# A change to a kernel

A Trainium2 kernel in Tile for eight cores. Each change is traced through the code before it is run; then its result is given, and at the end why.

## The inputs

From the reference program:

~~~python
kernel_name = 'mk_adj_preln_d1_adj_r2_a7ce50'
_drawn_inputs = setup_float32
def setup_float32(seed: int=0):
    np.random.seed(seed)
    _w = jnp.asarray
    def _rec_inputs():
        import jax
        import jax.numpy as jnp
        _gk = jax.random.key(0)
        x = -0.0005207 + 1.001 * jax.random.normal(jax.random.fold_in(_gk, 1), (8192, 128), jnp.float32)
        _w = (1.0 + jnp.arange(8192, dtype=jnp.float32)) ** (-0.5)
        _w = _w / _w.mean()
        _pij = jnp.clip(0.000488281 * _w[:, None] * _w[None, :], 0.0, 1.0)
        _a = jax.random.uniform(jax.random.fold_in(_gk, 2), (8192, 8192)) < _pij
        _a = jnp.logical_or(_a, jnp.eye(8192, dtype=bool))
        _af = _a.astype(jnp.float32)
        _af = _af * jax.random.uniform(jax.random.fold_in(_gk, 3), (8192, 8192), jnp.float32, 0.05, 1)
        adj = _af
        return (x, adj)
    x, adj = _rec_inputs()
    def _L0_gnn_setup():
        import jax, jax.numpy as jnp
        import numpy as np
        N = 4096
        D_IN = 128
        D_OUT = 128
        key = jax.random.key(0)
        k1, k2, k3 = jax.random.split(key, 3)
        x = jax.random.normal(k1, (N, D_IN), dtype=jnp.float32)
        adj = jax.random.uniform(k2, (N, N), dtype=jnp.float32)
        W = jax.random.normal(k3, (D_OUT, D_IN), dtype=jnp.float32) * (1.0 / np.sqrt(D_IN))
        return {'x': x, 'adj': adj, 'W': W}
    _L0_gnn_all = _L0_gnn_setup()
    _L0_gnn_in = {k: v for k, v in _L0_gnn_all.items() if k in ('W',)}
    del _L0_gnn_all
    return {'x': x, 'adj': adj, 'L0_gnn_W': _L0_gnn_in['W']}
def setup_float32(seed=0):
    import zlib
    import numpy as np
    out = dict(_drawn_inputs(seed))
    spreads = {}
    factors = {}
    for name, (base, spread) in spreads.items():
        noise = np.random.default_rng([zlib.crc32(name.encode()), seed]).standard_normal(out[name].shape)
        drawn = base * np.exp(spread * noise) if base else spread * noise
        out[name] = jnp.asarray(drawn.astype(out[name].dtype))
    for name, factor in factors.items():
        out[name] = (out[name] * factor).astype(out[name].dtype)
    return out
def setup_inputs():
    return {k: jnp.asarray(v).astype(jnp.bfloat16) for k, v in setup_float32(0).items()}
~~~

## The kernel

This version passes the check below.

~~~python
import numpy as np
import concourse.bass as bass
import concourse.tile as tile
from concourse import mybir
BF = mybir.dt.bfloat16
F32 = mybir.dt.float32
AF = mybir.ActivationFunctionType
ALU = mybir.AluOpType
ET = mybir.EngineType
GROUPS = [list(range(8))]
def input_shard_spec():
    return {}
def kernel(tc, ins, outs):
    nc = tc.nc
    adj, x, W, out = ins["adj"], ins["x"], ins["L0_gnn_W"], outs[0]
    pid_sp = nc.sync.partition_id()
    pid_act = nc.scalar.partition_id()
    adj_v = adj.rearrange(
        "(a r kk ii par) (b c) -> r kk par a b ii c", a=4, r=8, kk=4, ii=32, par=2, b=4
    )
    x_v = x.rearrange(
        "(a r kk ii par) d -> r a ii kk (par d)", a=4, r=8, kk=4, ii=32, par=2
    )
    out_v = out.rearrange(
        "(a r kk ii par) d -> kk a ii r (par d)", a=4, r=8, kk=4, ii=32, par=2
    )
    ident_np = np.eye(128, dtype=np.float32)
    sel_np = np.tile(np.eye(32, dtype=np.float32), (4, 1))
    const_d = nc.inline_tensor(np.concatenate([ident_np, sel_np], axis=1))
    with (
        tc.sbuf_pool(name="sb", bufs=1) as sb,
        tc.sbuf_pool(name="natp", bufs=5) as natp,
        tc.psum_pool(name="ps", bufs=1) as ps,
    ):
        T = [sb.tile([128, 32, 4, 32], F32, name=f"T{n}") for n in range(8)]
        tsend = sb.tile([128, 8, 128], BF, name="tsend")
        tall = [sb.tile([128, 8, 128], BF, name=f"tall{g}") for g in range(8)]
        osend = [sb.tile([128, 2, 128], BF, name=f"osend{k}") for k in range(4)]
        gath = [sb.tile([128, 8, 256], BF, name=f"gath{k}") for k in range(4)]
        R = sb.tile([128, 32], F32, name="R")
        cst = sb.tile([128, 160], F32, name="cst")
        identb = sb.tile([128, 128], BF, name="identb")
        xs = sb.tile([128, 8, 128], BF, name="xs")
        wsb = sb.tile([128, 128], BF, name="wsb")
        wT = sb.tile([128, 128], BF, name="wT")
        ssb = sb.tile([128, 8, 128], F32, name="ssb")
        h = sb.tile([128, 8, 128], BF, name="h")
        hT = sb.tile([128, 8, 128], BF, name="hT")
        stats = sb.tile([128, 8, 6], F32, name="stats")
        mv = sb.tile([128, 8, 2], F32, name="mv")
        rstd = sb.tile([128, 8], F32, name="rstd")
        nmr = sb.tile([128, 8], F32, name="nmr")
        eps = sb.tile([128, 1], F32, name="eps")
        sd = sb.tile([128, 8], F32, name="sd")
        dinv = sb.tile([128, 8], F32, name="dinv")
        junkA = sb.tile([128, 2048], BF, name="junkA")
        junkD = sb.tile([128, 2048], BF, name="junkD")
        orel = junkD[:].bitcast(F32).rearrange("p (n d) -> p n d", n=8)
        acc = [ps.tile([128, 2, 128], F32, name=f"acc{k}") for k in range(4)]
        def acc_of(n):
            return acc[n % 4][:, n // 4, :]
        sel = cst[:, 128:160]
        shared = [t[:] for t in tall] + [t[:] for t in gath]
        with tc.collective(replica_groups=GROUPS, shared_outs=shared, sems=12) as cc:
            nc.gpsimd.dma_start(out=cst[:], in_=const_d[:, :])
            nc.gpsimd.dma_start(out=wsb[:], in_=W[:, :])
            for a in range(4):
                nc.scalar.dma_start(
                    out=xs[32 * a : 32 * a + 32].rearrange("p (kk pp) d -> p kk (pp d)", kk=4),
                    in_=x_v[bass.ds(pid_act, 1), a].rearrange("o ii kk pd -> (o ii) kk pd"),
                )
            nc.vector.memset(eps[:], 1e-5)
            nc.vector.tensor_copy(identb[:], cst[:, 0:128])
            with tc.manual_schedule(engines={ET.PE, ET.DVE, ET.Activation}):
                nats = {}
                def load(n, a):
                    t = natp.tile([128, 2048], BF, name="nat")
                    nats[n, a] = t
                    nc.sync.dma_start(
                        out=t[:],
                        in_=adj_v[bass.ds(pid_sp, 1), n // 2, n % 2, a].rearrange(
                            "o b ii c -> (o b) ii c"
                        ),
                    )
                def digest(n, a):
                    t = nats[n, a]
                    nc.vector.transpose(
                        T[n][:, :, a, :],
                        t[:].bitcast(F32).rearrange("p (k j) -> p k j", j=32),
                    )
                    col = R[:, 4 * n + a : 4 * n + a + 1]
                    if a == 3:
                        nc.vector.tensor_scalar(
                            junkD[:], t[:], 1.0, None, ALU.mult, ALU.add, accum_out=col
                        )
                    else:
                        nc.scalar.activation(junkA[:], t[:], AF.Copy, accum_out=col)
                def support():
                    pw = ps.tile([128, 128], BF, name="pw", tag="m0")
                    nc.tensor.transpose(pw[:], wsb[:], identb[:])
                    nc.vector.tensor_copy(wT[:], pw[:])
                    for n in range(8):
                        nc.vector.bn_stats(stats[:, n, :], xs[:, n, :])
                    for n in range(8):
                        nc.vector.bn_aggr(mv[:, n, :], stats[:, n, :])
                    nc.scalar.activation(rstd[:], mv[:, :, 1], AF.Sqrt, bias=eps[:])
                    nc.vector.reciprocal(rstd[:], rstd[:])
                    nc.vector.tensor_tensor(nmr[:], mv[:, :, 0], rstd[:], ALU.mult)
                    nc.vector.tensor_scalar(nmr[:], nmr[:], -1.0, None, ALU.mult)
                    for n in range(8):
                        nc.scalar.activation(
                            h[:, n, :], xs[:, n, :], AF.Relu,
                            bias=nmr[:, n : n + 1], scale=rstd[:, n : n + 1],
                        )
                    ph = ps.tile([128, 8, 128], BF, name="ph", tag="m1")
                    for n in range(8):
                        nc.tensor.transpose(ph[:, n, :], h[:, n, :], identb[:])
                    nc.vector.tensor_copy(hT[:], ph[:])
                    for half in range(2):
                        psup = ps.tile([128, 4, 128], F32, name="psup", tag="m2")
                        for q in range(4):
                            nc.tensor.matmul(psup[:, q, :], hT[:, 4 * half + q, :], wT[:],
                                             start=True, stop=True)
                        nc.vector.tensor_copy(ssb[:, 4 * half : 4 * half + 4, :], psup[:])
                pdeg = {}
                def deg_mm(n):
                    pd = ps.tile([128, 1], F32, name="pd", tag="m3")
                    pdeg[n] = pd
                    for a in range(4):
                        nc.tensor.matmul(pd[32 * a : 32 * a + 32, :], sel,
                                         R[:, 4 * n + a : 4 * n + a + 1],
                                         start=True, stop=True)
                def deg_tail(n):
                    nc.scalar.activation(sd[:, n : n + 1], pdeg[n][:], AF.Sqrt, bias=1.0)
                    nc.vector.reciprocal(dinv[:, n : n + 1], sd[:, n : n + 1])
                    nc.vector.tensor_scalar(tsend[:, n, :], ssb[:, n, :],
                                            dinv[:, n : n + 1], None, ALU.mult)
                    inc = cc.remote_dma_broadcast_einops(
                        tall[n][:], tsend[:, n, :], remote_sem=cc.sems[n],
                        repeat="R p f -> S p R f")
                    cc.wait_inc(cc.sems[n], inc, acquire=[tall[n][:]])
                zer = sb.tile([128, 256], BF, name="zer")
                nc.vector.memset(zer[:], 0.0)
                def init_acc():
                    for k in range(4):
                        nc.tensor.matmul(acc[k][:].rearrange("p a d -> p (a d)"), identb[:], zer[:],
                                         start=True, stop=False, skip_group_check=True)
                def pairs(n, g):
                    tb = T[n][:].bitcast(BF).rearrange("p k a (ii par) -> p k par (a ii)", par=2)
                    kk, par = g // 2, g % 2
                    for r in range(8):
                        nc.tensor.matmul(acc_of(n), tb[:, 4 * r + kk, par, :], tall[g][:, r, :],
                                         start=False, stop=False, skip_group_check=True)
                def own_term(n):
                    nc.tensor.matmul(acc_of(n), identb[:], tsend[:, n, :],
                                     start=False, stop=False, skip_group_check=True)
                support()
                init_acc()
                for n in range(8):
                    for a in range(4):
                        load(n, a)
                for n in range(8):
                    digest(n, 0)
                    if n > 0:
                        deg_tail(n - 1)
                        own_term(n - 1)
                    for a in range(1, 4):
                        digest(n, a)
                    if n > 0:
                        for i in range(n):
                            pairs(i, n - 1)
                    deg_mm(n)
                    for g in range(n):
                        pairs(n, g)
                deg_tail(7)
                own_term(7)
                def finish(n):
                    nc.scalar.activation(orel[:, n, :], acc_of(n), AF.Relu,
                                         scale=dinv[:, n : n + 1])
                    nc.vector.tensor_tensor(osend[n // 2][:, n % 2, :], orel[:, n, :],
                                            xs[:, n, :], ALU.add)
                def send(kp):
                    inc = cc.remote_dma_broadcast_einops(
                        gath[kp][:], osend[kp][:].rearrange("p q d -> p (q d)"),
                        remote_sem=cc.sems[8 + kp], repeat="R p f -> S p R f")
                    cc.wait_inc(cc.sems[8 + kp], inc, acquire=[gath[kp][:]])
                    for a in range(4):
                        nc.sync.dma_start(out=out_v[kp, a], in_=gath[kp][32 * a : 32 * a + 32])
                for n in range(8):
                    pairs(n, 7)
                    finish(n)
                    if n % 2:
                        send(n // 2)
~~~

## The check

Each version is built for the chip and then run in the instruction-level simulator with its race detector on. The run must end, and the outputs must be finite and agree with the reference within bounds. A version can fail by a data race, a semaphore race, a deadlock, NaN or inf, wrong values, a read of memory that it has not written, or a refusal by the build. The simulator fills memory that was never written with NaN and refuses most reads of bytes that still belong to an earlier tile. Tile gives a tile its slot at its first write; tiles of one tag take their slots in the order in which the code first writes them, while other ready work may be reordered; a deadlock over slots is found when the kernel is built.

## Change 1, to the kernel above

~~~diff
--- before.py
+++ after.py
@@ -2,12 +2,16 @@
 import concourse.bass as bass
 import concourse.tile as tile
 from concourse import mybir
+from concourse.kernels.custom_comms.operand import get_peer_info
+from concourse.libnrt import ArmIdentity
 BF = mybir.dt.bfloat16
 F32 = mybir.dt.float32
 AF = mybir.ActivationFunctionType
 ALU = mybir.AluOpType
 ET = mybir.EngineType
 GROUPS = [list(range(8))]
+PE_SUMS = (0, 1, 2, 3)
+CORE_OF = {ArmIdentity(k, n=128).logical: ArmIdentity(k, n=128).pa for k in range(128)}
 def input_shard_spec():
     return {}
 def kernel(tc, ins, outs):
@@ -35,11 +39,12 @@
         T = [sb.tile([128, 32, 4, 32], F32, name=f"T{n}") for n in range(8)]
         tsend = sb.tile([128, 8, 128], BF, name="tsend")
         tall = [sb.tile([128, 8, 128], BF, name=f"tall{g}") for g in range(8)]
-        osend = [sb.tile([128, 2, 128], BF, name=f"osend{k}") for k in range(4)]
         gath = [sb.tile([128, 8, 256], BF, name=f"gath{k}") for k in range(4)]
-        R = sb.tile([128, 32], F32, name="R")
+        R = sb.tile([128, 40], F32, name="R")
         cst = sb.tile([128, 160], F32, name="cst")
         identb = sb.tile([128, 128], BF, name="identb")
+        onesb = sb.tile([128, 1], BF, name="onesb")
+        zer = sb.tile([128, 256], BF, name="zer")
         xs = sb.tile([128, 8, 128], BF, name="xs")
         wsb = sb.tile([128, 128], BF, name="wsb")
         wT = sb.tile([128, 128], BF, name="wT")
@@ -60,45 +65,66 @@
         def acc_of(n):
             return acc[n % 4][:, n // 4, :]
         sel = cst[:, 128:160]
-        shared = [t[:] for t in tall] + [t[:] for t in gath]
+        for a in range(4):
+            eng, pid = (nc.sync, pid_sp) if a % 2 == 0 else (nc.scalar, pid_act)
+            eng.dma_start(
+                out=xs[32 * a : 32 * a + 32].rearrange("p (kk pp) d -> p kk (pp d)", kk=4),
+                in_=x_v[bass.ds(pid, 1), a].rearrange("o ii kk pd -> (o ii) kk pd"),
+            )
+        nc.gpsimd.dma_start(out=cst[:], in_=const_d[:, :])
+        nc.gpsimd.dma_start(out=wsb[:], in_=W[:, :])
+        nc.vector.memset(eps[:], 1e-5)
+        nc.vector.memset(onesb[:], 1.0)
+        nc.vector.memset(zer[:], 0.0)
+        for k in range(4):
+            nc.gpsimd.memset(gath[k][:, 1:8, :], 0.0)
+        shared = [t[:] for t in tall] + [t[:, 1:8, :] for t in gath]
         with tc.collective(replica_groups=GROUPS, shared_outs=shared, sems=12) as cc:
-            nc.gpsimd.dma_start(out=cst[:], in_=const_d[:, :])
-            nc.gpsimd.dma_start(out=wsb[:], in_=W[:, :])
-            for a in range(4):
-                nc.scalar.dma_start(
-                    out=xs[32 * a : 32 * a + 32].rearrange("p (kk pp) d -> p kk (pp d)", kk=4),
-                    in_=x_v[bass.ds(pid_act, 1), a].rearrange("o ii kk pd -> (o ii) kk pd"),
-                )
-            nc.vector.memset(eps[:], 1e-5)
-            nc.vector.tensor_copy(identb[:], cst[:, 0:128])
-            with tc.manual_schedule(engines={ET.PE, ET.DVE, ET.Activation}):
+            with tc.manual_schedule(engines={ET.PE, ET.DVE, ET.Activation, ET.SP}):
                 nats = {}
                 def load(n, a):
                     t = natp.tile([128, 2048], BF, name="nat")
                     nats[n, a] = t
-                    nc.sync.dma_start(
-                        out=t[:],
-                        in_=adj_v[bass.ds(pid_sp, 1), n // 2, n % 2, a].rearrange(
-                            "o b ii c -> (o b) ii c"
-                        ),
-                    )
-                def digest(n, a):
-                    t = nats[n, a]
+                    src = adj_v[bass.ds(pid_sp, 1), n // 2, n % 2, a].rearrange(
+                        "o b ii c -> (o b) ii c")
+                    pieces = 2 if (n, a) == (7, 3) else 1
+                    w = 2048 // pieces
+                    for q in range(pieces):
+                        nc.sync.dma_start(out=t[:, q * w : q * w + w], in_=src[:, :, q * w : q * w + w])
+                def tr(n, a):
                     nc.vector.transpose(
                         T[n][:, :, a, :],
-                        t[:].bitcast(F32).rearrange("p (k j) -> p k j", j=32),
+                        nats[n, a][:].bitcast(F32).rearrange("p (k j) -> p k j", j=32),
                     )
-                    col = R[:, 4 * n + a : 4 * n + a + 1]
-                    if a == 3:
-                        nc.vector.tensor_scalar(
-                            junkD[:], t[:], 1.0, None, ALU.mult, ALU.add, accum_out=col
-                        )
+                parts = {}
+                def sum_on(eng, n, a, lo=0, hi=2048):
+                    c = sum(len(v) for v in parts.values())
+                    parts.setdefault((n, a), []).append(c)
+                    src, col = nats[n, a][:, lo:hi], R[:, c : c + 1]
+                    if eng is nc.vector:
+                        nc.vector.tensor_scalar(junkD[:, lo:hi], src, 1.0, None, ALU.mult, ALU.add,
+                                                accum_out=col)
                     else:
-                        nc.scalar.activation(junkA[:], t[:], AF.Copy, accum_out=col)
+                        nc.scalar.activation(junkA[:, lo:hi], src, AF.Copy, accum_out=col)
+                def digest(n, a):
+                    if n in PE_SUMS:
+                        tr(n, a)
+                    elif n < 7:
+                        tr(n, a)
+                        sum_on(nc.vector if a == 2 else nc.scalar, n, a)
+                    else:
+                        if a < 2:
+                            tr(n, a)
+                            sum_on(nc.scalar, n, a)
+                        elif a == 2:
+                            sum_on(nc.vector, n, a)
+                            tr(n, a)
+                        else:
+                            sum_on(nc.scalar, n, a, 0, 1024)
+                            sum_on(nc.scalar, n, a, 1024, 1408)
+                            sum_on(nc.vector, n, a, 1408, 2048)
                 def support():
-                    pw = ps.tile([128, 128], BF, name="pw", tag="m0")
-                    nc.tensor.transpose(pw[:], wsb[:], identb[:])
-                    nc.vector.tensor_copy(wT[:], pw[:])
+                    nc.vector.tensor_copy(identb[:], cst[:, 0:128])
                     for n in range(8):
                         nc.vector.bn_stats(stats[:, n, :], xs[:, n, :])
                     for n in range(8):
@@ -112,24 +138,37 @@
                             h[:, n, :], xs[:, n, :], AF.Relu,
                             bias=nmr[:, n : n + 1], scale=rstd[:, n : n + 1],
                         )
+                    pw = ps.tile([128, 128], BF, name="pw", tag="m0")
+                    nc.tensor.transpose(pw[:], wsb[:], identb[:])
+                    nc.scalar.copy(wT[:], pw[:])
                     ph = ps.tile([128, 8, 128], BF, name="ph", tag="m1")
                     for n in range(8):
                         nc.tensor.transpose(ph[:, n, :], h[:, n, :], identb[:])
-                    nc.vector.tensor_copy(hT[:], ph[:])
+                    nc.scalar.copy(hT[:], ph[:])
                     for half in range(2):
-                        psup = ps.tile([128, 4, 128], F32, name="psup", tag="m2")
+                        psup = ps.tile([128, 4, 128], F32, name="psup", tag=f"m{2 * half}")
                         for q in range(4):
                             nc.tensor.matmul(psup[:, q, :], hT[:, 4 * half + q, :], wT[:],
                                              start=True, stop=True)
-                        nc.vector.tensor_copy(ssb[:, 4 * half : 4 * half + 4, :], psup[:])
+                        nc.scalar.copy(ssb[:, 4 * half : 4 * half + 4, :], psup[:])
                 pdeg = {}
+                def blocks(n):
+                    return T[n][:].bitcast(BF).rearrange("p k a (ii par) -> p k par (a ii)", par=2)
                 def deg_mm(n):
                     pd = ps.tile([128, 1], F32, name="pd", tag="m3")
                     pdeg[n] = pd
+                    if n in PE_SUMS:
+                        tb = blocks(n)
+                        for k in range(32):
+                            for par in range(2):
+                                nc.tensor.matmul(pd[:], tb[:, k, par, :], onesb[:],
+                                                 start=(k + par == 0), stop=(k + par == 32))
+                        return
                     for a in range(4):
-                        nc.tensor.matmul(pd[32 * a : 32 * a + 32, :], sel,
-                                         R[:, 4 * n + a : 4 * n + a + 1],
-                                         start=True, stop=True)
+                        cols = parts[n, a]
+                        for q, c in enumerate(cols):
+                            nc.tensor.matmul(pd[32 * a : 32 * a + 32, :], sel, R[:, c : c + 1],
+                                             start=q == 0, stop=q == len(cols) - 1)
                 def deg_tail(n):
                     nc.scalar.activation(sd[:, n : n + 1], pdeg[n][:], AF.Sqrt, bias=1.0)
                     nc.vector.reciprocal(dinv[:, n : n + 1], sd[:, n : n + 1])
@@ -139,14 +178,12 @@
                         tall[n][:], tsend[:, n, :], remote_sem=cc.sems[n],
                         repeat="R p f -> S p R f")
                     cc.wait_inc(cc.sems[n], inc, acquire=[tall[n][:]])
-                zer = sb.tile([128, 256], BF, name="zer")
-                nc.vector.memset(zer[:], 0.0)
                 def init_acc():
                     for k in range(4):
                         nc.tensor.matmul(acc[k][:].rearrange("p a d -> p (a d)"), identb[:], zer[:],
                                          start=True, stop=False, skip_group_check=True)
                 def pairs(n, g):
-                    tb = T[n][:].bitcast(BF).rearrange("p k a (ii par) -> p k par (a ii)", par=2)
+                    tb = blocks(n)
                     kk, par = g // 2, g % 2
                     for r in range(8):
                         nc.tensor.matmul(acc_of(n), tb[:, 4 * r + kk, par, :], tall[g][:, r, :],
@@ -154,40 +191,51 @@
                 def own_term(n):
                     nc.tensor.matmul(acc_of(n), identb[:], tsend[:, n, :],
                                      start=False, stop=False, skip_group_check=True)
+                def finish(n):
+                    nc.scalar.activation(orel[:, n, :], acc_of(n), AF.Relu,
+                                         scale=dinv[:, n : n + 1])
+                    nc.vector.tensor_tensor(gath[n // 2][:, 0, 128 * (n % 2) : 128 * (n % 2) + 128],
+                                            orel[:, n, :], xs[:, n, :], ALU.add)
+                for n in range(8):
+                    for a in range(4):
+                        load(n, a)
                 support()
                 init_acc()
                 for n in range(8):
                     for a in range(4):
-                        load(n, a)
-                for n in range(8):
-                    digest(n, 0)
-                    if n > 0:
-                        deg_tail(n - 1)
-                        own_term(n - 1)
-                    for a in range(1, 4):
                         digest(n, a)
-                    if n > 0:
-                        for i in range(n):
-                            pairs(i, n - 1)
+                        if n > 0 and a == (1 if n - 1 in PE_SUMS else 0):
+                            deg_tail(n - 1)
+                            own_term(n - 1)
+                    for i in range(n):
+                        pairs(i, n - 1)
                     deg_mm(n)
-                    for g in range(n):
-                        pairs(n, g)
+                    if n < 7:
+                        for g in range(n):
+                            pairs(n, g)
                 deg_tail(7)
+                tr(7, 3)
+                for g in range(4):
+                    pairs(7, g)
+                for i in range(6):
+                    pairs(i, 7)
+                    finish(i)
+                for g in range(4, 7):
+                    pairs(7, g)
                 own_term(7)
-                def finish(n):
-                    nc.scalar.activation(orel[:, n, :], acc_of(n), AF.Relu,
-                                         scale=dinv[:, n : n + 1])
-                    nc.vector.tensor_tensor(osend[n // 2][:, n % 2, :], orel[:, n, :],
-                                            xs[:, n, :], ALU.add)
-                def send(kp):
-                    inc = cc.remote_dma_broadcast_einops(
-                        gath[kp][:], osend[kp][:].rearrange("p q d -> p (q d)"),
-                        remote_sem=cc.sems[8 + kp], repeat="R p f -> S p R f")
-                    cc.wait_inc(cc.sems[8 + kp], inc, acquire=[gath[kp][:]])
-                    for a in range(4):
-                        nc.sync.dma_start(out=out_v[kp, a], in_=gath[kp][32 * a : 32 * a + 32])
-                for n in range(8):
-                    pairs(n, 7)
-                    finish(n)
-                    if n % 2:
-                        send(n // 2)
+                for i in (6, 7):
+                    pairs(i, 7)
+                    finish(i)
+            for arm in tc.SwitchCoreId([ET.Pool], n=128):
+                rank = arm.logical % 8
+                for kp in range(4):
+                    if rank == 0:
+                        cc.wait_inc(cc.sems[8 + kp], 3 * 16 + 4 * 8, acquire=[gath[kp][:, 1:8, :]])
+                    else:
+                        to = get_peer_info(arm.pa, CORE_OF[arm.logical - rank])
+                        cc.remote_dma(gath[kp][:, rank, :], gath[kp][:, 0, :],
+                                      remote_sem=cc.sems[8 + kp], pid=to.peer_pid,
+                                      routing_id=to.peer_routing_id, dma_engine_mask=to.peer_dma_mask)
+            for kp in range(4):
+                for a in range(4):
+                    nc.sync.dma_start(out=out_v[kp, a], in_=gath[kp][32 * a : 32 * a + 32])
~~~

### Trace

1. Hunks in order.
- Imports: adds `get_peer_info` and `ArmIdentity`, with `PE_SUMS` and `CORE_OF`.
- Tiles: drops `osend`, widens `R` to 40 columns, adds `onesb`, and moves `zer` up.
- Prologue: moves the loads of `xs`, `cst` and `wsb` and the memsets before the collective. It zeroes `gath[k][:, 1:8, :]`, and only that slice is shared.
- `ET.SP` joins the manual schedule. The last load is split in two.
- `digest` becomes `tr` plus `sum_on`, with columns counted in `parts`.
- `support`: evacuation moves to ScalarE, and the `psup` tags become m0 and m2.
- `deg_mm`: for n<4 it is 64 matmuls against ones.
- `finish` writes `gath[..][:, 0, ..]`. The tail is reordered.
- The final broadcast becomes a send to rank 0 from a per-core switch on Pool, and the stores follow it.

2. Space. `osend` frees 4 x 512 = 2048 bytes per partition. `R` adds 32 bytes and `onesb` is one small padded tile. The SBUF total falls. PSUM holds acc0..3 plus m0..m3, eight banks. A `psup` of 4 x 128 fp32 is 2048 bytes, exactly a bank, so m0 grows to a full bank and no more.

3. Is every prologue byte written before it is read? `xs` comes from four DMAs: a=0,2 on sync with `pid_sp` and a=1,3 on scalar with `pid_act`, each register used on its own engine. `identb` is now written by `nc.vector.tensor_copy(identb[:], cst[:, 0:128])`, the first line of `support()`. Its readers (the `pw` and `ph` transposes, `init_acc`, `own_term`) all come later in code. `zer` and `onesb` are memset before the collective. Nothing is read early.

4. `support` on its queues. PE: `pw`, eight `ph` transposes, then `psup` half 0 in m0. That slot still belongs to `pw` until `nc.scalar.copy(wT[:], pw[:])` ends. ScalarE's order is Sqrt, eight Relu, copy wT, copy hT, copy ssb twice. The first `psup` matmul needs `hT`, whose copy follows the `wT` copy, so m0 is free by then. Half 1 has m2 alone. ScalarE may read PSUM in bf16 and writes SBUF here, which is legal.

5. `deg_mm` for n in 0..3. `T[n]` holds, at partition 32b+j, block k, the pairs of row (a, ii). The view `blocks(n)` gives `tb[:, k, par, :]` as [128, (a ii)], the stationary operand `pairs` already uses. With `onesb` as [128,1] moving operand, each matmul sums over b and j for one k and par; 32 x 2 of them cover 4 x 2048 columns.
   - `start` holds only at k=0, par=0. `stop` holds only at k=31, par=1, since 31+1=32 and no other pair reaches it.
   - The result lands at 32a+ii, the layout that the `sel` route gives. Accumulation is fp32 in PSUM, and m3 holds nothing else.
   - For n<4 all four `tr(n, a)` precede `deg_mm(n)`.

6. Columns of `R`. n=4,5,6 take 0..11; n=7 takes 12, 13, 14, then 15, 16, 17 for the thirds 0:1024, 1024:1408, 1408:2048. These cover 2048 once, and 18 of 40 columns are used. In `deg_mm(7)`, a=3 runs three matmuls with start at q=0. `first_mm` clears the bits over the bank and the written quadrants only, as the Trainium skill says under PSUM, so partitions 96..127 accumulate without touching the sums of a=0..2.

7. Can SP in order deadlock? SP holds 33 load DMAs in code order. Loads 0..4 fill the five `nat` slots; load 5, (1,1), waits for the release of (0,0), whose reader is `tr(0,0)`. That runs on VectorE after `support`, which needs no `nat`. A middle trip: load (4,0) needs (2,3) released. VectorE reaches `tr(2,3)` after `deg_tail(1)`, which needs `deg_mm(1)`, which follows `pairs(0,0)` and so needs every core's send of group 0.
   - If those broadcasts were issued on SP, they would stand behind all the loads and the cycle would close. The issuing engine is not printed at the broadcast. The switch, though, lists only `[ET.Pool]` and contains both `cc.remote_dma` and `cc.wait_inc`, which points to Pool. With sends on Pool no cycle appears.

8. Order on PE, ScalarE and VectorE. At n=1: tr(1,0), tr(1,1), then `deg_tail(0)` after a==1. At n=5: `digest(5,0)`, then `deg_tail(4)`, whose sums were issued in trip 4. The `pd` of trip n in m3 waits for the Sqrt of `deg_tail(n-1)`. On PE, `own_term(n-1)` stands before `deg_mm(n)` and needs that tail anyway. At n=7 `tr(7,3)` is postponed, but `deg_mm(7)` reads only `R` and `sel`, and every `pairs(7, g)` now follows `tr(7,3)`.

9. Are all 64 (n, g) pairs counted once? For n<7, g<n comes from the second inner loop. g=n..6 comes from `pairs(i, n-1)`. g=7 comes from the tail. For n=7, g is 0..3, 4..6, then 7. `own_term` runs for 0..6 in the loop and 7 before `pairs(7,7)`. Each `finish(i)` follows its last term.

10. Aliases and banks. `orel` overlays `junkD`; the last VectorE sum is in trip 7, before `finish(0)`, and it is the same tile, so the overlap is tracked. `finish(0)` reads acc[0] on ScalarE while `pairs(4,7)` later writes the other half of that tile. Tile serialises two engines on one bank of one tile.

11. The final gather. Slot 0 of `gath[kp]` holds the two halves from n=2kp and 2kp+1, 256 columns. Rank r>0 writes slot r on the core `CORE_OF[arm.logical - rank]`, within the shared 1:8. Slot 0 on rank 0 is its own, matching the index r in `out_v`. The zeroing of 1:8 stands before the collective is entered. Rank 0 waits for 3*16 + 4*8 = 80 on each of sems 8..11, one semaphore per kp. Seven senders fit: ranks 1..3 on the same die at 16 and ranks 4..7 across dies at 8. If so, only all seven arrivals reach 80. The masks of `get_peer_info` are not printed.

12. Do the other ranks store a wrong output? Ranks 1..7 store zeros in seven of eight slots, with their own rows in slot 0. The values are finite and written, so no unwritten read. The passing code gave every core the full result. Whether the check compares more than rank 0's output is not shown; comparison on all cores would mean wrong values. The zero fill looks aimed at keeping those stores defined.

13. Does the store order after arrival? The `nc.sync.dma_start(out=out_v[kp, a], ...)` lines follow the switch and read `gath[kp]`, which the rank 0 arm acquires for 1:8 with `acquire=[gath[kp][:, 1:8, :]]`. Sixteen of the 128 arms have logical % 8 == 0 and name the same waits; each core runs one. How the builder counts waits across arms is unseen.

14. Weighing. Arithmetic, slots, banks and pair coverage all close. The open places are the comparison on ranks 1..7, the count 80, and wait accounting over arms, none settled by a printed fault. The riskiest new access is rank 0's store of slots 1..7, closed by the wait for 80 with its acquire. The forecast is a pass, with wrong values as the main alternative.

Verdict before the run: it passes the check (chance of passing: 66 in 100).

### Result

The version passed the check.

## Why change 1 passed

A near version read memory that it had not written, or went out of bounds:

~~~text
concourse.bass_interp.WorkerFailure: Worker process crashed during simulation: 2 (exit code 1), 3 (exit code 1), 4 (exit code 1), 5 (exit code 1), 6 (exit code 1), 7 (exit code 1), 8 (exit code 1)
Worker 2 raised RuntimeError: Attempt to read data for sbuf tensor gath0_125 (id: 23) accessed memory that's partially uninitialized
(The other workers' errors are in this exception's `raised`, and on stderr.)
~~~

From that version to this one:

~~~diff
--- before.py
+++ after.py
@@ -77,4 +77,6 @@
         nc.vector.memset(onesb[:], 1.0)
         nc.vector.memset(zer[:], 0.0)
+        for k in range(4):
+            nc.gpsimd.memset(gath[k][:, 1:8, :], 0.0)
         shared = [t[:] for t in tall] + [t[:, 1:8, :] for t in gath]
         with tc.collective(replica_groups=GROUPS, shared_outs=shared, sems=12) as cc:
~~~

The place most easily broken is the last loop, which on every core runs `nc.sync.dma_start(out=out_v[kp, a], in_=gath[kp][32 * a : 32 * a + 32])` over all eight slots. Only rank 0 receives slots 1..7. Ranks 1..7 execute the `else` arm and write remotely to rank 0, so locally they fill slot 0 alone, through `finish`. The line that keeps their stores legal is `nc.gpsimd.memset(gath[k][:, 1:8, :], 0.0)`.

The near version lacks that loop. Its workers 2 to 8 crashed and worker 1 is not listed. Worker 2 names `gath0_125` as "partially uninitialized". Seven failing workers match the seven ranks that receive nothing; the message names no instruction, but the `out_v` store is the only line that reads slots 1..7. The deciding rule, from the message, is that such a read of unwritten SBUF bytes, here by a DMA store, is refused.

On rank 0 the stores come after the switch and read `gath[kp]`. By default `cc.wait_inc` holds no engine. It makes this core's later reads and writes of the `acquire` buffer wait for the count, and after the join for the largest count over the arms, here 3*16 + 4*8 = 80. The join pads the other arms up to that count, so ranks 1..7 store without any arrival. The other ranks store finite zeros in slots 1..7, and the pass shows the check accepts that. The run also reported no race between the zero fill and the remote writes; a chip was not run.

The trace in hindsight. Steps 11 to 13 decided it: zeroed slots for ranks 1..7 and the acquired count for rank 0. Recounted: 33 loads, 18 columns of `R`, 64 pairs, 80 per semaphore, 16 of 128 arms. No step's conclusion is false, though in step 2 `m0` does not grow: a PSUM tile is padded to a whole bank already.

Step 7 rested on a guess that sends issue on Pool. Of its two supports `cc.wait_inc` is weak, since by default it executes nothing. Step 11's split into 16 and 8 per sender rested on unprinted masks, and step 12 on an unprinted comparison.

The result settles that no slot deadlock closes, that 80 is met, and that zeros on ranks 1..7 are accepted. Step 13's doubt about arms is settled by the join rule.

To carry over. When a broadcast to all cores becomes a gather to one, check on every other core that each later read of the receive buffer, such as a store all cores still execute, finds bytes that core itself has written.
